# A change to a kernel

A Trainium2 kernel in raw Bass. Each change is traced through the code before it is run; then its result is given, and at the end why.

## The inputs

From the reference program:

~~~python
kernel_name = 'mk_prb_d1_jaxref_r8_49c55d'
_drawn_inputs = setup_inputs
def setup_inputs(seed: int=0):
    np.random.seed(seed)
    _w = jnp.asarray
    def _L0_attn_setup():
        import jax, jax.numpy as jnp
        import numpy as np
        D_MODEL = 256
        HEADS = 16
        HEAD_DIM = D_MODEL // HEADS
        key = jax.random.key(seed)
        k1, k2, k3 = jax.random.split(key, 3)
        B, S = (1, 256)
        x = jax.random.normal(k1, (B, S, D_MODEL), dtype=jnp.float32)
        Wqkv_w = jax.random.normal(k2, (D_MODEL + 2 * HEAD_DIM, D_MODEL), dtype=jnp.float32) * D_MODEL ** (-0.5)
        Wqkv_b = jnp.zeros((D_MODEL + 2 * HEAD_DIM,), dtype=jnp.float32)
        out_w = jax.random.normal(k3, (D_MODEL, D_MODEL), dtype=jnp.float32) * D_MODEL ** (-0.5)
        out_b = jnp.zeros((D_MODEL,), dtype=jnp.float32)
        return {'x': x, 'Wqkv_w': Wqkv_w, 'Wqkv_b': Wqkv_b, 'out_w': out_w, 'out_b': out_b}
    _L0_attn_in = _L0_attn_setup()
    def _L0_ffn_setup():
        import jax, jax.numpy as jnp
        import numpy as np
        D_MODEL = 256
        FFN_HIDDEN = 256
        N_EXPERTS = 16
        TOP_K = 4
        key = jax.random.key(seed)
        k1, k2, k3, k4, k5 = jax.random.split(key, 5)
        scale = 1.0 / np.sqrt(D_MODEL)
        x = jax.random.normal(k1, (2, 512, D_MODEL), dtype=jnp.float32)
        w_router = jax.random.normal(k2, (N_EXPERTS, D_MODEL), dtype=jnp.float32) * scale
        w_gate = jax.random.normal(k3, (N_EXPERTS, D_MODEL, FFN_HIDDEN), dtype=jnp.float32) * scale
        w_up = jax.random.normal(k4, (N_EXPERTS, D_MODEL, FFN_HIDDEN), dtype=jnp.float32) * scale
        w_down = jax.random.normal(k5, (N_EXPERTS, FFN_HIDDEN, D_MODEL), dtype=jnp.float32) * (1.0 / np.sqrt(FFN_HIDDEN))
        return {'x': x, 'w_router': w_router, 'w_gate': w_gate, 'w_up': w_up, 'w_down': w_down}
    _L0_ffn_in = _L0_ffn_setup()
    _d = {'L0_attn_x': _L0_attn_in['x'], 'L0_attn_Wqkv_w': _L0_attn_in['Wqkv_w'], 'L0_attn_Wqkv_b': _L0_attn_in['Wqkv_b'], 'L0_attn_out_w': _L0_attn_in['out_w'], 'L0_attn_out_b': _L0_attn_in['out_b'], 'L0_ffn_w_router': _L0_ffn_in['w_router'], 'L0_ffn_w_gate': _L0_ffn_in['w_gate'], 'L0_ffn_w_up': _L0_ffn_in['w_up'], 'L0_ffn_w_down': _L0_ffn_in['w_down']}
    _x0 = _d['L0_attn_x']
    _d['L0_attn_x'] = jax.random.normal(jax.random.fold_in(jax.random.key(seed), 1), (8, 256, 256), dtype=_x0.dtype)
    del _x0
    return _d
def setup_inputs(seed=0):
    import zlib
    import numpy as np
    out = dict(_drawn_inputs(seed))
    spreads = {'L0_attn_Wqkv_b': (0.0, 0.1), 'L0_attn_out_b': (0.0, 0.1)}
    factors = {}
    for name, (base, spread) in spreads.items():
        noise = np.random.default_rng([zlib.crc32(name.encode()), seed]).standard_normal(out[name].shape)
        drawn = base * np.exp(spread * noise) if base else spread * noise
        out[name] = jnp.asarray(drawn.astype(out[name].dtype))
    for name, factor in factors.items():
        out[name] = (out[name] * factor).astype(out[name].dtype)
    return out
~~~

## The kernel

This version passes the check below. Parts that the changes do not touch are left out, as marked.

~~~python
from contextlib import ExitStack
import concourse.bass as bass
from concourse import mybir
ALU = mybir.AluOpType
ACT = mybir.ActivationFunctionType
AX = mybir.AxisListType
F32 = mybir.dt.float32
F32R = mybir.dt.float32r
BF16 = mybir.dt.bfloat16
I32 = mybir.dt.int32
U32 = mybir.dt.uint32
F16 = mybir.dt.float16
P = 128
TOP_K = 4
# ... lines 15 to 18 left out
        self.eng, self.sem, self.n = eng, sem, 0
# ... lines 20 to 23 left out
def attention_and_experts(nc, x, wqkv, bqkv, wout, bout, wrouter, wgate, wup, wdown, out):
    B, S, D = x.shape
    E, _, F = wgate.shape
    T = B * S
    NT = T // P
    HD = (wqkv.shape[0] - D) // 2
    H = D // HD
    KC = D // P
    FC = F // P
# ... lines 33 to 38 left out
    NB = 12
    NHP = H // NU
    RING = 16
    YRING = 4
    KBUF = 3
    MT = (T * TOP_K + E * (P - 1)) // P
    TURNS, REST = MT // RING, MT % RING
    HOTS = 6
    MTE = MT + MT % 2
    assert (D, S, F, HD, E, KC, FC) == (2 * P, 2 * P, 2 * P, 16, 16, 2, 2) and T & (T - 1) == 0
# ... lines 49 to 52 left out
    xn_d = nc.dram_tensor("xn_d", (T, D + E), F32).ap()
    q_d = nc.dram_tensor("q_d", (2 * B, 2, KC, P, HALF), F32).ap()
    k_d = nc.dram_tensor("k_d", (2, HD, T), F32).ap()
    odd_d = nc.dram_tensor("odd_d", (T, D), F32).ap()
    with ExitStack() as ctx:
        def sb(name, shape, dt=F32):
            return ctx.enter_context(nc.sbuf_tensor(name, shape, dt))
        def sem(name):
            return ctx.enter_context(nc.semaphore(name))
        bank = ctx.enter_context(nc.psum_tensor("bank", [P, 8, 512], F32))
        with nc.sbuf_tensor("early", [P, (E - 4) * KC * 2 * F], F32) as early:
            with nc.sbuf_tensor("qs_wgu", [P, 2, H, HALF], F32R) as qs_wgu:
                pass
        wgu = sb("wgu", [P, E * KC, 2 * F])
        wdn = sb("wdn", [P, E * FC, D])
        HOT_E = 8
        tables = wgu[:, HOT_E * KC:(HOT_E + 4) * KC, :].rearrange("p r f -> p (r f)")
# ... lines 70 to 75 left out
        xs = sb("xs", [P, NT, D])
        k_all = wdn[0:64, (E - 4) * FC:, :].rearrange("p r f -> p (r f)").bitcast(F32R)
# ... lines 78 to 82 left out
        out_buf = sb("out_buf", [P, 4 * D])
        ctx_n = out_buf[:, 0:2 * D].rearrange("p (a d) -> p a d", a=2)
        cxt = out_buf[:, 2 * D:].rearrange("p (a c t) -> p a c t", a=2, c=KC)
# ... lines 86 to 90 left out
        ident = sb("ident", [P, P])
# ... lines 92 to 95 left out
        fixed = sb("fixed", [P, NU * P + KC * D + KC * 48])
        after_q = fixed[:, 0:NU * P].rearrange("p (u k) -> p u k", u=NU)
        wqT = fixed[:, NU * P:NU * P + KC * D].rearrange("p (c d) -> p c d", c=KC)
        wvrkT = fixed[:, NU * P + KC * D:].rearrange("p (c e) -> p c e", c=KC)
        woT = sb("woT", [P, KC, D])
# ... lines 101 to 103 left out
        bo = sb("bo", [P, D])
# ... lines 105 to 124 left out
        slot_i = sb("slot_i", [P, NT, TOP_K], I32)
        slot_p = sb("slot_p", [P, NT, TOP_K], I32)
        slot_f = sb("slot_f", [P, NT, TOP_K])
        slot_pf = sb("slot_pf", [P, NT, TOP_K])
        slot_jf = sb("slot_jf", [P, NT, TOP_K], F16)
        iota_j = sb("iota_j", [P, MTE], F16)
        iota_p = sb("iota_p", [P, P])
        row_no = sb("row_no", [P, NT])
        tile_no = sb("tile_no", [1, MT])
        tile_ge = sb("tile_ge", [1, MT, E], BF16)[:]
        tile_ef = sb("tile_ef", [1, MT])
        tile_e = sb("tile_e", [1, MT], I32)
        slots = sb("slots", [P, MT], I32)
        get_row = sb("get_row", [P, MT], I32)
        WORK = 32 * 256
        with nc.sbuf_tensor("qs_late", [P, 2, 2, H, HALF], F32R) as qs_late:
            pass
        late = sb("late", [P, WORK])
        qs = [qs_wgu[:], qs_late[:, 0], qs_late[:, 1]]
        def carve(region, spans, at=0):
            found = []
            for n in spans:
                found.append(region[:, at:at + n])
                at += n
            assert at <= region.shape[1]
            return found
        QBUF = 3
        v_qhl, v_xnT, v_xn, v_kv = carve(early, [QBUF * 2 * KC * GW, 2 * KC * GW, 2 * GT * D, 2 * 2 * GW])
        xn = v_xn.rearrange("p (b u d) -> p b u d", b=2, u=GT)
        xnT = v_xnT.rearrange("p (b c t) -> p b c t", b=2, c=KC)
        qhl = v_qhl.bitcast(F32R).rearrange("p (b a m t) -> p b a m t", b=QBUF, a=2, m=KC)
        khl = v_kv[32:48, :].bitcast(F32R).rearrange("p (b a t) -> p b a t", b=2, a=2)
        vr = v_kv[0:32, :].rearrange("p (b a t) -> p b a t", b=2, a=2)[:, :, 0]
        v_wn, v_wo = carve(pt[:].rearrange("p a u q -> p (a u q)"), [KC * D + D, KC * D])
# ... lines 159 to 164 stand in the diff
                     ks[:, (B - 2) % KBUF].bitcast(F32).rearrange("p v k -> p (v k)")):
            xg += carve(home, [D + E] * (RING // 4))
        xT = v_xT.rearrange("p (b c t) -> p b c t", b=2, c=KC)
        hh = v_h.rearrange("p (b f) -> p b f", b=2)
        hT = v_hT.rearrange("p (b c t) -> p b c t", b=2, c=FC)
        ys = v_y.rearrange("p (r d) -> p r d", r=YRING)
        x_in = [sem(f"x_in{g}") for g in range(NG)]
        w_in = sem("w_in")
        b_in = sem("b_in")
        wo_in = sem("wo_in")
        bo_in = sem("bo_in")
        experts_in = sem("experts_in")
        masks = sem("masks")
        consts = sem("consts")
        w_ps = sem("w_ps")
        w_act = sem("w_act")
        bias_scaled = sem("bias_scaled")
        var_ready = sem("var_ready")
        std_ready = sem("std_ready")
        dve_ln = sem("dve_ln")
        scaled = sem("scaled")
        xn_ready = sem("xn_ready")
        xb_ready = sem("xb_ready")
        xn_stored = [sem(f"xn_stored{b}") for b in range(2)]
        xT_ps = sem("xT_ps")
        xT_act = sem("xT_act")
        xT_dve = sem("xT_dve")
        proj_ps = sem("proj_ps")
        vr_ready = sem("vr_ready")
        kh_ready = sem("kh_ready")
        kl_ready = sem("kl_ready")
        qh_ready = sem("qh_ready")
        ql_ready = sem("ql_ready")
        q_stored = [sem(f"q_stored{g}") for g in range(NG)]
# ... lines 199 to 210 left out
        place_ps = sem("place_ps")
        route_ready = sem("route_ready")
        tile_e_ready = sem("tile_e_ready")
        coef_ready = sem("coef_ready")
        coef_stored = sem("coef_stored")
        slots_cast = sem("slots_cast")
        hot_p_ready = sem("hot_p_ready")
        hot_j_ready = sem("hot_j_ready")
        rows_written = sem("rows_written")
        list_ps = sem("list_ps")
        rows_ready = sem("rows_ready")
        q_in = [[sem(f"q_in{b}{h}") for h in range(2)] for b in range(3)]
        k_ready = sem("k_ready")
        qs_padded = sem("qs_padded")
        p1_ps = sem("p1_ps")
        max_done = sem("max_done")
        max_joined = sem("max_joined")
        dve_mx = sem("dve_mx")
        nm_ps = sem("nm_ps")
        nm_ready = sem("nm_ready")
        m_in = [sem(f"m_in{b}") for b in range(3)]
        s_ps = sem("s_ps")
        exp_done = sem("exp_done")
        pv_ps = sem("pv_ps")
        ct_ready = sem("ct_ready")
        c_ps = sem("c_ps")
        rden_ready = sem("rden_ready")
        ctx_ready = sem("ctx_ready")
        t_ps = sem("t_ps")
        cxt_ready = sem("cxt_ready")
        o_ps = sem("o_ps")
        o_added = sem("o_added")
        gathered = [sem(f"gathered{r}") for r in range(RING)]
# ... lines 244 to 254 stand in the diff
        odd_zeroed = sem("odd_zeroed")
        merged = sem("merged")
        XT_BANK = [0, 6]
        LIST_AT = 2 * NB + 9
        LIST_EVERY = 2
        MAX_AHEAD = NB + 2 * NU
        CHOICE_PARTS = [(0, 2), (2, 4)]
        COUNT_AT = (0, 10)
        N_W = 4
        N_EXP = 3 * B
        block = ctx.enter_context(nc.Block())
        def ctx_bank(b, qt):
            return 0 if (b, qt) == (B - 1, 1) else 6
        def out_bank(b, qt):
            return 1 if (b, qt) == (B - 1, 1) else 7
        def tiles_on(r):
            return TURNS + (r < REST)
        def listed_at(step):
            t, left = divmod(step - LIST_AT, LIST_EVERY)
            return t if left == 0 and 0 <= t < NT else None
        def block_of(n):
            half, kt, u = ((0, 0), (1, 0), (1, 1))[n // NU] + (n % NU,)
            return half, u, (NU + 1 + u if kt else NU if half else u)
        @block.sync
        def _(sp):
            def load_x(g):
                sp.dma_start(xs[:, g * GT:(g + 1) * GT, :],
                             x_rows[g * GW:(g + 1) * GW, :].rearrange("(u p) d -> p u d", p=P)
                             ).then_inc(x_in[g], 16)
            def column(bias):
                return bias.rearrange("(p a) -> p a", a=1)
            load_x(0)
            sp.dma_start(wq_nat, wqkv[0:D, :].rearrange("(m p) d -> p m d", p=P)).then_inc(w_in, 16)
            sp.dma_start(wvrk_nat[0:16, :], wqkv[D + HD:D + 2 * HD, :]).then_inc(w_in, 16)
            sp.dma_start(wvrk_nat[16:32, :], wrouter).then_inc(w_in, 16)
            sp.dma_start(wvrk_nat[32:48, :], wqkv[D:D + HD, :]).then_inc(w_in, 16)
# ... lines 291 to 295 left out
            sp.dma_start(bvrk[0:16, :], column(bqkv[D + HD:D + 2 * HD])).then_inc(b_in, 16)
            sp.dma_start(bvrk[32:48, :], column(bqkv[D:D + HD])).then_inc(b_in, 16)
# ... lines 298 to 312 left out
            def store_xn(g):
                sp.wait_ge(xn_ready, GT * (g + 1))
                sp.dma_start(xn_d[g * GW:(g + 1) * GW, 0:D].rearrange("(u p) d -> p u d", p=P), xn[:, g % 2]
# ... lines 316 to 348 left out
            def zero_odd(part):
# ... lines 350 to 352 left out
                sp.dma_start(rows.rearrange("(u p) d -> p u d", p=P), zeros.unsqueeze(1).to_broadcast([P, NT // 2, D])
                             ).then_inc(odd_zeroed, 16)
            zero_odd(0)
            for b in range(B - 1):
                if b and b + 2 < B:
                    sp.wait_ge(s_ps, b * NB)
                    load_q(b + 2, 1)
                load_m(b + 1)
                if b + 3 < B:
                    sp.wait_ge(s_ps, b * NB + NU)
                    load_q(b + 3, 0)
                if b == 1:
                    sp.wait_ge(coef_ready, 2)
                    sp.dma_start(xn_d[:, D:D + E].rearrange("(t p) e -> p t e", p=P), logits[:]).then_inc(coef_stored, 16)
# ... lines 367 to 375 left out
        def _(pool):
# ... lines 377 to 379 left out
            for t in (ident, ident_b):
                const(pool.memset(t[:, :], 0.0))
            for t in (ident, ident_b):
                const(pool.affine_select(out=t[:, :], in_=t[:, :], compare_op=ALU.not_equal, fill=1.0, base=0,
# ... lines 384 to 387 left out
            const(pool.affine_select(out=from_q[:], in_=from_q[:], compare_op=ALU.is_ge, fill=0.0, base=-64,
                               pattern=[[-1, QC]], channel_multiplier=1))
            const(pool.affine_select(out=after_q[:], in_=after_q[:], compare_op=ALU.not_equal, fill=MASKED, base=63,
                               pattern=[[-QC, NU], [1, P]], channel_multiplier=-1))
            const(pool.affine_select(out=below[:], in_=below[:], compare_op=ALU.is_ge, fill=0.0, base=-1,
# ... lines 393 to 398 left out
            const(pool.iota(iota_e[:], [[1, E]], base=0, channel_multiplier=0,
                      allow_small_or_imprecise_dtypes=True))
            const(pool.iota(row_no[:], [[P, NT]], base=1, channel_multiplier=1, allow_small_or_imprecise_dtypes=True))
            const(pool.iota(iota_p[:], [[1, P]], base=0, channel_multiplier=0, allow_small_or_imprecise_dtypes=True))
            const(pool.iota(tile_no[:], [[1, MT]], base=0, channel_multiplier=0,
                      allow_small_or_imprecise_dtypes=True))
            const(pool.affine_select(out=after_q[:], in_=after_q[:], compare_op=ALU.is_ge, fill=MASKED, base=95 * P * P + QC,
# ... lines 406 to 413 left out
            def from_rows(buf):
                for half in range(2):
                    for h in range(0, H, H // 4):
                        pool.tensor_copy(qs[buf][64:96, half, h:h + H // 4].rearrange("p h (u q) -> p (h u) q", q=QC),
# ... lines 418 to 425 left out
            def copy_k(b):
                pool.wait_ge(k_all_in, 64 if b < 2 else 128 if b < 4 else 192)
                if b >= KBUF:
                    pool.wait_ge(s_ps, (b - KBUF + 1) * NB)
# ... lines 430 to 452 left out
            def weigh_choices(part):
# ... lines 454 to 456 left out
                pool.tensor_tensor(logits[:, ts], probs[:, ts], wide(rowstat[:, ts].unsqueeze(2)), ALU.mult
                                   ).then_inc(coef_ready, 1)
            shift_logits(0)
            for g in range(1, NG):
                add_bias(g)
            pool.wait_ge(xb_ready, NT)
            copy_k(2)
            pool.wait_ge(k_ready, 6)
            weigh_choices(0)
            shift_logits(1)
            weigh_choices(1)
            pool.wait_ge(coef_ready, 2)
            copy_k(3)
            copy_k(4)
            pool.wait_ge(k_ready, 10)
            pool.wait_ge(route_ready, 1)
            pool.tensor_copy(slot_pf[:], slot_p[:]).then_inc(slots_cast, 1)
            pool.wait_ge(slots_cast, 1)
            COPIES = {5: 5, 11: 6}
            for t in range(NT):
                if t in COPIES:
                    pool.wait_ge(hot_p_ready, TOP_K * t)
                    copy_k(COPIES[t])
                    pool.wait_ge(k_ready, 2 * COPIES[t] + 2)
                if t >= HOTS:
                    pool.wait_ge(list_ps, t - HOTS + 1)
                for c in range(TOP_K):
                    pool.tensor_scalar(hot_p[:, t % HOTS, c], iota_p[:], slot_pf[:, t, c:c + 1], None, ALU.is_equal
                                       ).then_inc(hot_p_ready, 1)
            pool.wait_ge(hot_p_ready, TOP_K * NT)
            copy_k(7)
            pool.wait_ge(k_ready, 2 * B)
            pool.wait_ge(coef_stored, 16)
            pool.wait_ge(rows_ready, 1)
            last_row = pool.to_reg(T - 1)
            def gather(j):
# ... lines 493 to 499 stand in the diff
            def send(j):
                pool.wait_ge(y_ready, j + 1)
                if j == 0:
                    pool.wait_ge(base_stored, 32)
                elif j == 1:
                    pool.wait_ge(odd_zeroed, 32)
                else:
                    pool.wait_ge(y_sent[(j - 2) % YRING], 16 * ((j - 2) // YRING + 1))
                pool.indirect_dma_start(
                    odd_d if j % 2 else out_rows, bass.IndirectOffsetOnAxis(ap=slots[:, j:j + 1], axis=0), ys[:, j % YRING, :], None,
                    bounds_check=last_row, oob_is_err=False, compute_op=ALU.add).then_inc(y_sent[j % YRING], 16)
            for j in range(RING):
                gather(j)
            have = RING
            for j in range(MT):
                send(j)
                while have < min(MT, RING + (j + 1) * 6 // 7):
                    gather(have)
                    have += 1
            for r in range(RING):
                pool.wait_ge(gathered[r], 16 * tiles_on(r))
            for r in range(YRING):
                pool.wait_ge(y_sent[r], 16 * ((MT - r + YRING - 1) // YRING))
            long_rows = "(r a) d -> r (a d)"
            pool.dma_start(out_rows.rearrange(long_rows, a=8), odd_d.rearrange(long_rows, a=8), accum_op=ALU.add,
                           max_dma_last_dim=8192
                           ).then_inc(merged, 16)
        @block.tensor
        def _(pe):
            pe.wait_ge(masks, 4)
            pe.wait_ge(w_in, 16 * N_W)
            for c in range(KC):
                for m in range(KC):
                    last = pe.transpose(bank[:, 6, c * D + m * P:c * D + (m + 1) * P],
                                        wq_nat[:, m, c * P:(c + 1) * P], ident[:, :])
            last.then_inc(w_ps, 1)
            for c in range(KC):
                last = pe.transpose(bank[:, 5, c * 48:(c + 1) * 48], wvrk_nat[0:48, c * P:(c + 1) * P],
                                    ident[0:48, 0:48])
            last.then_inc(w_ps, 1)
            def transpose_x(g):
                if g == 1:
                    pe.wait_ge(w_act, 2)
                for u in range(GT):
                    pe.wait_ge(xn_ready, GT * g + u + 1)
                    for c in range(KC):
                        t = pe.transpose(bank[:, XT_BANK[g % 2] + c, u * P:(u + 1) * P], xn[:, g % 2, u, c * P:(c + 1) * P],
                                         ident[:, :])
# ... lines 548 to 552 left out
            def scores_for_max(b, n):
                N = b * NB + n
# ... lines 555 to 565 left out
            def project(g):
# ... lines 567 to 571 left out
                for c in range(KC):
                    mm = pe.matmul(bank[0:48, 2, :], wvrkT[:, c, :], xnT[:, g % 2, c, :],
                                   start=(c == 0), stop=(c == KC - 1))
                mm.then_inc(proj_ps, 1)
                if g < NG - 1:
                    transpose_x(g + 1)
                for m in range(KC):
# ... lines 579 to 583 left out
                    for c in range(KC):
                        mm = pe.matmul(bank[:, 3 + m, :], wqT[:, c, m * P:(m + 1) * P], xnT[:, g % 2, c, :],
                                       start=(c == 0), stop=(c == KC - 1))
                    mm.then_inc(proj_ps, 1)
            transpose_x(0)
            pe.wait_ge(w_act, 2)
            for g in range(NG):
# ... lines 591 to 594 left out
                for u in range(GT):
                    t = pe.transpose(bank[:, 5, u * 32:(u + 1) * 32], vr[:, g % 2, u * P:(u + 1) * P],
                                     ident[0:32, 0:32])
                t.then_inc(vrT_ps, 1)
            pe.wait_ge(wo_in, 16)
            for c in range(KC):
                for m in range(KC):
                    last = pe.transpose(bank[:, 6, c * D + m * P:c * D + (m + 1) * P],
                                        wo_nat[:, m, c * P:(c + 1) * P], ident[:, :])
            last.then_inc(w_ps, 1)
            def transpose_max(b):
# ... lines 606 to 608 left out
                pe.transpose(bank[:, 7, 0:P], pmax[:, b % 2].rearrange("p a h u -> p (a h u)"), ident[:, :]).then_inc(nm_ps, 1)
            def scores(b, n):
                N = b * NB + n
# ... lines 612 to 616 left out
                pe.matmul(bank[:, 3 + N % 2, :], k, q, start=True, stop=True).then_inc(s_ps, 1)
            def weigh_v(b, g):
# ... lines 619 to 624 left out
                for j in range(4):
                    mm = pe.matmul(bank[32 * j:32 * j + 32, 5, :], v_all[:, 2 * b + kt, :], weights[:, j],
                                   start=(kt == 0), stop=(g != 1), skip_group_check=True)
                mm.then_inc(pv_ps, 1)
            def context(b, qt):
# ... lines 630 to 634 left out
                for h in range(NHP):
                    t = pe.transpose(bank[:, ctx_bank(b, qt), h * P:(h + 1) * P], ct[:, qt, h, :], ident[:, :])
                t.then_inc(c_ps, 1)
            def transpose_context(b, qt):
# ... lines 639 to 642 left out
                for c in range(KC):
                    t = pe.transpose(bank[:, out_bank(b, qt), c * P:(c + 1) * P], ctx_n[:, qt, c * P:(c + 1) * P], ident[:, :])
                t.then_inc(t_ps, 1)
            def project_out(b, qt):
                pe.wait_ge(cxt_ready, 2 * b + qt + 1)
                for c in range(KC):
                    mm = pe.matmul(bank[:, out_bank(b, qt), D:2 * D], cxt[:, qt, c, :], woT[:, c, :], start=(c == 0),
                                   stop=(c == KC - 1))
                mm.then_inc(o_ps, 1)
            def list_rows(t):
                pe.wait_ge(hot_p_ready, TOP_K * (t + 1))
                pe.wait_ge(rows_written, t + 1)
                for c in range(TOP_K):
                    mm = pe.matmul(bank[:, 2, 0:MTE], hot_p[:, t % HOTS, c], hot_j[:, t % HOTS, c],
                                   start=(t == 0 and c == 0), stop=(t == NT - 1 and c == TOP_K - 1), skip_group_check=True)
                mm.then_inc(list_ps, 1)
            def ahead(b, s):
                n = b * NB + s + MAX_AHEAD
                if n < B * NB:
                    scores_for_max(n // NB, n % NB)
            def batch(b):
                for s in range(NB):
                    ahead(b, s)
                    scores(b, s)
                    if listed_at(b * NB + s) is not None:
                        list_rows(listed_at(b * NB + s))
# ... lines 669 to 686 left out
                    if s == 8:
                        context(b, 0)
                    if s == 9:
                        weigh_v(b, 1)
            def count_choices():
                pe.wait_ge(masks, 21 + 4 * KBUF)
                pe.wait_ge(chosen_ready, len(CHOICE_PARTS))
                pe.wait_ge(vr_ready, NG)
                pe.wait_ge(kl_ready, NG)
                flat = chosen[:].rearrange("p t e -> p (t e)")
                wide = (NT + 1) * E
                pe.matmul(bank[:, 2, 0:wide], below[:, :], flat, start=True, stop=False, skip_group_check=True)
                for d in range(1, NT + 1):
                    mm = pe.matmul(bank[:, 2, d * E:wide], ones_b[:, :], flat[:, 0:wide - d * E], start=False,
                                   stop=(d == NT), skip_group_check=True)
                mm.then_inc(place_ps, 1)
            for n in range(NB // 3, NB):
                scores_for_max(0, n)
            for n in range(MAX_AHEAD - NB):
                scores_for_max(1, n)
                if n == 1:
                    transpose_max(0)
            pe.wait_ge(vl_ready, NG)
            pe.wait_ge(ql_ready, KC * NG)
            for b in range(B):
                batch(b)
            transpose_context(B - 1, 0)
            project_out(B - 1, 0)
            pe.wait_ge(experts_in, 16 * N_EXP)
            pe.wait_ge(tile_e_ready, 1)
            def tile_xT(j, r, came):
                pe.wait_ge(gathered[r], came)
                for c in range(KC):
                    t = pe.transpose(bank[:, 7, c * P:(c + 1) * P], xg[r][:, c * P:(c + 1) * P], ident[:, :])
# ... lines 721 to 759 stand in the diff
                if u == 1:
                    transpose_context(B - 1, 1)
                if u == 2:
                    project_out(B - 1, 1)
            weigh_v(B - 1, 2)
            pe.wait_ge(o_added, 2 * B - 1)
            tile_xT(0, 0, 16)
            tiles(0, 0, True)
# ... lines 768 to 779 stand in the diff
                ts = slice(g * GT, (g + 1) * GT)
                act.wait_ge(var_ready, g + 1)
                act.activation(std0[:, ts], var_e[:, ts], ACT.Sqrt).then_inc(std_ready, 1)
            def normalise(g):
                act.wait_ge(scaled, g + 1)
                if g >= 2:
                    act.wait_ge(xT_ps, 2 * (g - 1))
                    act.wait_ge(xn_stored[g % 2], 16 * (g // 2))
                for u in range(GT):
                    t = g * GT + u
                    act.activation(xn[:, g % 2, u, :], xs[:, t, :], ACT.Identity, bias=shift[:, t:t + 1],
                                   scale=rstd[:, t:t + 1]).then_inc(xn_ready, 1)
            def exp_tops(part):
                ts = slice(CHOICE_PARTS[part][0] * GT, CHOICE_PARTS[part][1] * GT)
                act.wait_ge(tops_shifted, part + 1)
                act.activation(top_x[:, ts], top_x[:, ts], ACT.Exp).then_inc(tops_exped, 1)
            def exp_logits(part):
                ts = slice(CHOICE_PARTS[part][0] * GT, CHOICE_PARTS[part][1] * GT)
                act.wait_ge(shifted, part + 1)
                act.activation(probs[:, ts], logits[:, ts], ACT.Exp).then_inc(exped, 1)
            def keep_xT(g):
                act.wait_ge(xT_ps, 2 * g + 1)
                if g >= 2:
                    act.wait_ge(proj_ps, 3 * (g - 1))
                act.activation(xnT[:, g % 2, 0, :], bank[:, XT_BANK[g % 2], :], ACT.Copy).then_inc(xT_act, 1)
            root(0)
            act.wait_ge(w_ps, 2)
            act.activation(wvrkT.rearrange("p c e -> p (c e)"), bank[:, 5, 0:KC * 48],
                           ACT.Copy).then_inc(w_act, 1)
            normalise(0)
            act.activation(wqT.rearrange("p c (m d h) -> p (c m) h d", m=KC, d=HD),
                           bank[:, 6, :].rearrange("p (m h d) -> p m h d", m=KC * KC, d=HD), ACT.Copy,
                           scale=QSCALE).then_inc(w_act, 1)
# ... lines 813 to 817 left out
            for g in range(NG):
# ... lines 819 to 841 left out
                act.activation(v_all[:, g * GT:(g + 1) * GT, 0:HD], vl[:, :, 0:HD], ACT.Copy)
                act.activation(logits[:, g * GT:(g + 1) * GT, :], vl[:, :, HD:HD + E], ACT.Copy
# ... lines 844 to 850 left out
            act.activation(woT[:].rearrange("p c e -> p (c e)"), bank[:, 6, :], ACT.Copy).then_inc(w_act, 1)
# ... lines 852 to 855 left out
            def exp_scores(b, n):
                N = b * NB + n
                G = N // NU
                act.wait_ge(s_ps, N + 1)
# ... lines 860 to 862 left out
            def keep_context(b, qt):
# ... lines 864 to 866 left out
                act.activation(ct[:, qt].rearrange("p h t -> p (h t)"), bank[:, 5, :], ACT.Copy).then_inc(ct_ready, 1)
            def keep_cxt(b, qt):
                act.wait_ge(t_ps, 2 * b + qt + 1)
                act.activation(cxt[:, qt].rearrange("p c t -> p (c t)"), bank[:, out_bank(b, qt), 0:D], ACT.Copy
                               ).then_inc(cxt_ready, 1)
            def load_experts(b, which):
                src = (wgate, wup, wdown)[which][bass.ds(b * (E // B), E // B)].rearrange("e (c p) f -> p (e c) f", p=P)
                rows = bass.ds(b * (E // B * KC), E // B * KC)
# ... lines 875 to 881 left out
                if b >= B - 2:
                    if which == 2:
                        act.wait_ge(k_ready, 2 * B)
                    else:
                        act.wait_ge(s_ps, NB * (B - 1))
                dst = wdn[:, rows, :] if which == 2 else wgu[:, rows, which * F:(which + 1) * F]
                act.dma_start(dst, src).then_inc(experts_in, 16)
            def write_rows(t):
                act.wait_ge(hot_j_ready, t + 1)
                act.activation(hot_j[:, t % HOTS], hot_j[:, t % HOTS], ACT.Copy, scale=row_no[:, t:t + 1]
                               ).then_inc(rows_written, 1)
            def batch(b):
                for s in range(NB):
                    exp_scores(b, s)
                    if (b, s) == (0, 5):
                        exp_tops(1)
                    if (b, s) == (0, 8):
                        exp_logits(1)
                    if listed_at(b * NB + s + 2) is not None:
                        write_rows(listed_at(b * NB + s + 2))
                    if b < 4 and s in (7, 9, 11):
                        load_experts(b, s // 2 - 3)
                    if b in (4, 5) and s == 5:
                        load_experts(b, 2)
                    if b == 5 and s in (7, 9):
                        load_experts(4, s // 9)
                    if b == B - 2 and s in (0, 2):
                        load_experts(5, s // 2)
                    if b == B - 2 and s in (7, 9):
                        load_experts(B - 2 + s // 9, 2)
                    if b == B - 1 and s < 4:
                        load_experts(B - 2 + s // 2, s % 2)
                    if b:
                        if s == 1:
                            keep_cxt(b - 1, 0)
                        if s == 2:
                            keep_context(b - 1, 1)
                        if s == 9:
                            keep_cxt(b - 1, 1)
                    if s == 6:
                        keep_context(b, 0)
# ... lines 923 to 928 stand in the diff
            def tile_xT(j, buf):
# ... lines 930 to 940 stand in the diff
                    tile_silu(j, u % 2)
                    if not (n == REST and u == n - 1):
# ... lines 943 to 959 stand in the diff
            def measure(g):
                ts = slice(g * GT, (g + 1) * GT)
                for t in range(ts.start, ts.stop):
                    dve.wait_ge(x_in[g], 16)
                    last = dve.bn_stats(stats[:, t, :], xs[:, t, :])
                ln(last)
                for t in range(ts.start, ts.stop):
                    last = dve.bn_aggr(mv[:, t, :], stats[:, t, :])
                ln(last)
                dve.tensor_scalar(var_e[:, ts], mv[:, ts, 1], LN_EPS, None, ALU.add).then_inc(var_ready, 1)
            def scale(g):
                ts = slice(g * GT, (g + 1) * GT)
                dve.wait_ge(std_ready, g + 1)
                ln(dve.reciprocal(rstd[:, ts], std0[:, ts]))
                ln(dve.tensor_tensor(rstd[:, ts], rstd[:, ts], var_e[:, ts], ALU.mult))
                ln(dve.tensor_tensor(rstd[:, ts], rstd[:, ts], std0[:, ts], ALU.add))
                ln(dve.tensor_scalar(rstd[:, ts], rstd[:, ts], 0.5, None, ALU.mult))
                ln(dve.reciprocal(rstd[:, ts], rstd[:, ts]))
                dve.scalar_tensor_tensor(out=shift[:, ts], in0=mv[:, ts, 0], scalar=-1.0, in1=rstd[:, ts],
                                         op0=ALU.mult, op1=ALU.mult).then_inc(scaled, 1)
            def keep_xT(g):
                dve.wait_ge(xT_ps, 2 * g + 2)
                if g >= 2:
                    dve.wait_ge(proj_ps, 3 * (g - 1))
                dve.tensor_copy(xnT[:, g % 2, 1, :], bank[:, XT_BANK[g % 2] + 1, :]).then_inc(xT_dve, 1)
            measure(0)
            scale(0)
            measure(1)
            keep_xT(0)
            scale(1)
            dve.wait_ge(b_in, 64)
            dve.tensor_scalar(bq_s[:, :], bq[:, :], QSCALE, None, ALU.mult).then_inc(bias_scaled, 1)
            measure(2)
# ... lines 993 to 995 left out
            def top_logits(part):
                start, stop = part_of(part)
                dve.wait_ge(vl_ready, stop // GT)
                for t in range(start, stop):
                    last = dve.max(top_w[:, t, :], logits[:, t, :])
                rt(last)
            def top_experts(start, stop):
                for t in range(start, stop):
                    last = dve.max_index(top_e[:, t, :], top_w[:, t, :], logits[:, t, :])
                rt(last)
# ... lines 1006 to 1021 left out
            def join_choices(part):
                start, stop = part_of(part)
                with nc.allow_low_precision(reason="each sum is 0 or 1"):
# ... lines 1025 to 1032 left out
            def row_max(b, n):
                N = b * NB + n
# ... lines 1035 to 1082 left out
            def expert_slots():
                dve.wait_ge(exped, len(CHOICE_PARTS))
                dve.wait_ge(coef_ready, len(CHOICE_PARTS))
                rt(dve.tensor_scalar(first_row[:, :], first_row[:, :], float(P), None, ALU.mult))
                rt(dve.tensor_tensor(probs[:], bank[:, 2, 0:NT * E].rearrange("p (t e) -> p t e", t=NT),
                                     first_row[:].unsqueeze(1).to_broadcast([P, NT, E]), ALU.add))
            def choice_slots(part):
                dve.wait_ge(xn_stored[1], 32)
                for k in range(2 * part, 2 * part + 2):
                    last = dve.tensor_tensor(cells[:, :, k, :], onehot[:, :, k, :], probs[:], ALU.mult)
                rt(last)
# ... lines 1094 to 1103 left out
            def tile_experts():
                rt(dve.tensor_tensor(tile_ge, tile_no[:].unsqueeze(2).to_broadcast([1, MT, E]),
                                     end[0:1].unsqueeze(1).to_broadcast([1, MT, E]), ALU.is_ge))
                rt(dve.tensor_reduce(tile_ef[:], tile_ge, AX.X, ALU.add))
                dve.tensor_scalar(tile_e[:], tile_ef[:], float(E - 1), None, ALU.min).then_inc(tile_e_ready, 1)
            def join_max(b):
                dve.wait_ge(max_done, NB * (b + 1))
# ... lines 1111 to 1119 left out
            def normalise_context(b, qt):
# ... lines 1121 to 1124 left out
                dve.tensor_tensor(ctx_n[:, qt].rearrange("p (h v) -> p h v", h=H), c[:, :, 0:HD],
                                  rden[:, qt, :].unsqueeze(2).to_broadcast([P, H, HD]), ALU.mult
                                  ).then_inc(ctx_ready, 1)
            def add_out(b, qt):
# ... lines 1129 to 1131 left out
                dve.tensor_tensor(tile, tile, bank[:, out_bank(b, qt), D:2 * D], ALU.add).then_inc(o_added, 1)
# ... lines 1133 to 1180 left out
            def batch(b):
                for s in range(NB):
                    if listed_at(b * NB + s + 4) is not None:
                        mark_tiles(listed_at(b * NB + s + 4))
                    if s == 6 and b < B - 1:
                        split_max(b + 1)
                    n = b * NB + s + MAX_AHEAD
                    if n < B * NB:
                        row_max(n // NB, n % NB)
                    if s == 3 and b < B - 1:
                        join_max(b + 1)
                    if b < 3:
                        route(b, s)
                    if b == 5 and s == 9:
                        dve.wait_ge(list_ps, NT)
                        rt(dve.tensor_scalar(slots[:, :], bank[:, 2, 0:MT], -1.0, None, ALU.add))
                        rt(dve.tensor_scalar(slots[:, :], slots[:, :], 2 * T - 1, None, ALU.bitwise_and))
                        dve.tensor_scalar(get_row[:, :], slots[:, :], T - 1, None, ALU.bitwise_and
                                          ).then_inc(rows_ready, 1)
                    if b:
                        if s == 4:
                            add_out(b - 1, 0)
                        if s == 6:
                            normalise_context(b - 1, 1)
                        if s == 11:
                            add_out(b - 1, 1)
                    if s == 10:
                        normalise_context(b, 0)
            for n in range(NB // 3, NB):
                row_max(0, n)
            join_max(0)
            split_max(0)
            sum_tops(0)
            for n in range(MAX_AHEAD - NB):
                row_max(1, n)
            for b in range(B):
                if b == B - 1:
                    tile_experts()
# ... lines 1219 to 1250 stand in the diff
def kernel(**inputs):
    import numpy as _np
    import concourse.bacc as _bacc
    from concourse import mybir as _mybir
    from concourse.bass_utils import run_bass_kernel_spmd as _run
    nc = _bacc.Bacc("TRN2", target_bir_lowering=False, num_devices=1)
    arrays, args = {}, []
    for name in _INS:
        a = _np.ascontiguousarray(inputs[name])
        arrays[f"in_{name}_dram"] = a
        args.append(nc.dram_tensor(f"in_{name}_dram", a.shape, _mybir.dt.from_np(a.dtype), kind="ExternalInput").ap())
    for i, (shape, dtype) in enumerate(_OUTS):
        dt = _mybir.dt.from_np(_np.dtype(dtype))
        args.append(nc.dram_tensor(f"out_{i}_dram", shape, dt, kind="ExternalOutput").ap())
    attention_and_experts(nc, *args)
    r = _run(nc, [arrays], core_ids=[0])
    return r.results[0]["out_0_dram"]
~~~

## The check

Each version is built for the chip and then run in the instruction-level simulator with its race detector on. The run must end, and the outputs must be finite and agree with the reference within bounds. A version can fail by a data race, a semaphore race, a deadlock, NaN or inf, wrong values, a read of memory that it has not written, or a refusal by the build. The simulator fills memory that was never written with NaN and refuses most reads of bytes that still belong to an earlier tile. The race detector takes semaphore waits and drains, with what follows from them, as order. Queue order serves between TensorE's matmuls and transposes, except in the row-tile case below; on another engine it does not order a compute instruction's write after an earlier compute instruction's read, whatever the distance. It also counts as data races, when nothing orders them, two engines on one PSUM bank and 32-partition quadrant, reads included; two matmuls from different row tiles of one tiling mode into one bank and quadrant; and two Pool instructions in which different Q7 cores both read or both write the same 16 partitions, the cores being counted from each operand's start partition. A wait on an engine's compute instruction covers its earlier compute instructions. Most reads of SBUF or PSUM bytes last written under another tensor's name are refused, padding included.

## Change 1, to the kernel above

~~~diff
--- before.py
+++ after.py
@@ -159,6 +159,7 @@
         wq_nat = v_wn[:, 0:KC * D].rearrange("p (m d) -> p m d", m=KC)
         wvrk_nat = v_wn[:, KC * D:KC * D + D]
         wo_nat = v_wo.rearrange("p (m d) -> p m d", m=KC)
+        wst = late[:, 0:2 * KC * 2 * F].rearrange("p (b c f) -> p b c f", b=2, c=KC)
         v_xg, v_xT, v_h, v_hT, v_y = carve(late, [NU * (D + E), 2 * D, 2 * F, 2 * F, YRING * D], at=WORK // 2)
         xg = []
         for home in (fixed[:], v_xg, ks[:, (B - 3) % KBUF].bitcast(F32).rearrange("p v k -> p (v k)"),
@@ -244,11 +245,10 @@
         y_sent = [sem(f"y_sent{r}") for r in range(YRING)]
         xgT_ps = sem("xgT_ps")
         xgT_ready = sem("xgT_ready")
+        w_staged = sem("w_staged")
         gu_ps = sem("gu_ps")
         silu_ready = sem("silu_ready")
         h_ready = sem("h_ready")
-        hT_ps = sem("hT_ps")
-        hT_ready = sem("hT_ready")
         dn_ps = sem("dn_ps")
         y_ready = sem("y_ready")
         base_stored = sem("base_stored")
@@ -493,7 +493,7 @@
                 if RING // 4 <= j < RING:
                     pool.wait_ge(s_ps, NB * (B - 2) + 2 * (j - RING // 4))
                 if j >= RING:
-                    pool.wait_ge(h_ready, j - RING + 1)
+                    pool.wait_ge(y_ready, j - RING + 1)
                 pool.indirect_dma_start(
                     xg[j % RING], None, xn_d, bass.IndirectOffsetOnAxis(ap=get_row[:, j:j + 1], axis=0),
                     bounds_check=last_row, oob_is_err=False).then_inc(gathered[j % RING], 16)
@@ -721,39 +721,33 @@
                 t.then_inc(xgT_ps, 1)
             def expert(j):
                 return pe.value_load(tile_e[0:1, bass.ds(j, 1)], min_val=0, max_val=E - 1)
-            def tile_gate_up(j, buf, e):
+            def tile_gate_up(j, buf):
                 pe.wait_ge(xgT_ready, j + 1)
-                for c in range(KC):
-                    mm = pe.matmul(bank[:, 2 + buf, :], xT[:, buf, c, :],
-                                   wgu[:, bass.ds(e * KC + c, 1), :], start=(c == 0), stop=(c == KC - 1))
+                pe.wait_ge(w_staged, j + 1)
+                for f in range(2 * FC):
+                    for c in range(KC):
+                        mm = pe.matmul(bank[:, 2 + buf, f * P:(f + 1) * P],
+                                       wst[:, buf, c, f * P:(f + 1) * P], xT[:, buf, c, :],
+                                       start=(c == 0), stop=(c == KC - 1))
                 mm.then_inc(gu_ps, 1)
-            def tile_hT(j, buf):
+            def tile_down(j, buf, e):
                 pe.wait_ge(h_ready, j + 1)
-                for c in range(FC):
-                    t = pe.transpose(bank[:, 6, c * P:(c + 1) * P], hh[:, buf, c * P:(c + 1) * P], ident[:, :])
-                t.then_inc(hT_ps, 1)
-            def tile_down(j, buf, e):
-                pe.wait_ge(hT_ready, j + 1)
                 for c in range(FC):
                     mm = pe.matmul(bank[:, 4 + buf, 0:D], hT[:, buf, c, :],
                                    wdn[:, bass.ds(e * FC + c, 1), :], start=(c == 0), stop=(c == FC - 1))
                 mm.then_inc(dn_ps, 1)
             def tiles(base, turn, first, n=RING):
-                es = {}
                 for u in range(n):
                     j = base + u
-                    es[u] = expert(j)
-                    tile_gate_up(j, u % 2, es[u])
-                    if not (first and u < 2) and u < 2:
-                        es[u - 2] = expert(j - 2)
+                    if not (first and u == 0):
+                        e = expert(j - 1)
+                    tile_gate_up(j, u % 2)
                     if not (n == REST and u == n - 1):
                         tile_xT(j + 1, (u + 1) % RING, turn * 16 + (32 if u == RING - 1 else 16))
-                    if not (first and u < 2):
-                        tile_down(j - 2, u % 2, es[u - 2])
+                    if not (first and u == 0):
+                        tile_down(j - 1, (u + 1) % 2, e)
                     if first:
                         last_output(u)
-                    if not (first and u == 0):
-                        tile_hT(j - 1, (u + 1) % 2)
             def last_output(u):
                 if u == 0:
                     context(B - 1, 1)
@@ -768,12 +762,7 @@
             with pe.Fori(1, TURNS) as i:
                 tiles(i * RING, i, False)
             tiles(TURNS * RING, TURNS, False, REST)
-            e0, e1 = expert(MT - 2), expert(MT - 1)
-            pe.wait_ge(y_ready, MT - 3)
-            tile_down(MT - 2, MT % 2, e0)
-            tile_hT(MT - 1, (MT - 1) % 2)
-            pe.wait_ge(y_ready, MT - 2)
-            tile_down(MT - 1, (MT - 1) % 2, e1)
+            tile_down(MT - 1, (MT - 1) % 2, expert(MT - 1))
         @block.scalar
         def _(act):
             def root(g):
@@ -923,6 +912,12 @@
             for b in range(B):
                 batch(b)
             keep_cxt(B - 1, 0)
+            def stage_weights(j, buf, last):
+                e = act.value_load(tile_e[0:1, bass.ds(j, 1)], min_val=0, max_val=E - 1)
+                if last is not None:
+                    act.wait_ge(gu_ps, last)
+                act.activation(wst[:, buf].rearrange("p c f -> p (c f)"),
+                               wgu[:, bass.ds(e * KC, KC), :].rearrange("p c f -> p (c f)"), ACT.Copy).then_inc(w_staged, 1)
             def tile_silu(j, buf):
                 act.wait_ge(gu_ps, j + 1)
                 act.activation(hh[:, buf, :], bank[:, 2 + buf, 0:F], ACT.Silu).then_inc(silu_ready, 1)
@@ -930,11 +925,6 @@
                 act.wait_ge(xgT_ps, j + 1)
                 act.activation(xT[:, buf].rearrange("p c t -> p (c t)"), bank[:, 7, 0:D], ACT.Copy
                                ).then_inc(xgT_ready, 1)
-            def tile_y(j, r, sent):
-                act.wait_ge(dn_ps, j + 1)
-                if sent is not None:
-                    act.wait_ge(y_sent[r], sent)
-                act.activation(ys[:, r, :], bank[:, 4 + r % 2, 0:D], ACT.Copy).then_inc(y_ready, 1)
             def tiles(base, turn, first, n=RING):
                 for u in range(n):
                     j = base + u
@@ -943,17 +933,15 @@
                         tile_xT(j + 1, (u + 1) % 2)
                     if first and u == 1:
                         keep_cxt(B - 1, 1)
-                    if not (first and u < 2):
-                        r = (u - 2) % YRING
-                        tile_y(j - 2, r, None if first and u - 2 < YRING else turn * (RING // YRING * 16) + (u - 2) // YRING * 16)
+                    if not (n == REST and u >= n - 2):
+                        stage_weights(j + 2, u % 2, j + 1)
             keep_context(B - 1, 1)
             tile_xT(0, 0)
+            stage_weights(1, 1, None)
             tiles(0, 0, True)
             with act.Fori(1, TURNS) as i:
                 tiles(i * RING, i, False)
             tiles(TURNS * RING, TURNS, False, REST)
-            for j in (MT - 2, MT - 1):
-                tile_y(j, j % YRING, 16 * (j // YRING))
         @block.vector
         def _(dve):
             ln = Steps(dve, dve_ln)
@@ -1219,32 +1207,34 @@
                 batch(b)
             add_out(B - 1, 0)
             dve.wait_ge(tile_e_ready, 1)
-            def tile_h(j, r):
-                buf = r % 2
+            def tile_h(j, buf):
+                dve.wait_ge(silu_ready, j + 1)
+                dve.tensor_tensor(hT[:, buf].rearrange("p c t -> p (c t)"), hh[:, buf, :], bank[:, 2 + buf, F:2 * F], ALU.mult
+                                  ).then_inc(h_ready, 1)
+            def tile_y(j, r, sent):
                 e = dve.value_load(tile_e[0:1, bass.ds(j, 1)], min_val=0, max_val=E - 1)
-                dve.wait_ge(silu_ready, j + 1)
-                dve.scalar_tensor_tensor(out=hh[:, buf, :], in0=hh[:, buf, :],
-                                         scalar=xg[r][:, bass.ds(e + D, 1)],
-                                         in1=bank[:, 2 + buf, F:2 * F], op0=ALU.mult, op1=ALU.mult
-                                         ).then_inc(h_ready, 1)
-            def tile_hT(j, buf):
-                dve.wait_ge(hT_ps, j + 1)
-                dve.tensor_copy(hT[:, buf].rearrange("p c t -> p (c t)"), bank[:, 6, 0:F]).then_inc(hT_ready, 1)
-            def tiles(base, first, n=RING):
+                dve.wait_ge(dn_ps, j + 1)
+                if sent is not None:
+                    dve.wait_ge(y_sent[r % YRING], sent)
+                dve.tensor_scalar(ys[:, r % YRING, :], bank[:, 4 + r % 2, 0:D], xg[r][:, bass.ds(e + D, 1)], None, ALU.mult
+                                  ).then_inc(y_ready, 1)
+            def tiles(base, turn, first, n=RING):
                 for u in range(n):
-                    tile_h(base + u, u)
+                    tile_h(base + u, u % 2)
                     if first:
                         if u == 0:
                             normalise_context(B - 1, 1)
                         if u == 2:
                             add_out(B - 1, 1)
                     if not (first and u == 0):
-                        tile_hT(base + u - 1, (u + 1) % 2)
-            tiles(0, True)
+                        sent = (u - 1) // YRING * 16
+                        tile_y(base + u - 1, (u - 1) % RING,
+                               None if first and u - 1 < YRING else turn * (RING // YRING * 16) + sent)
+            tiles(0, 0, True)
             with dve.Fori(1, TURNS) as i:
-                tiles(i * RING, False)
-            tiles(TURNS * RING, False, REST)
-            tile_hT(MT - 1, (MT - 1) % 2)
+                tiles(i * RING, i, False)
+            tiles(TURNS * RING, TURNS, False, REST)
+            tile_y(MT - 1, (MT - 1) % RING, (MT - 1) // YRING * 16)
 _INS = ['L0_attn_x', 'L0_attn_Wqkv_w', 'L0_attn_Wqkv_b', 'L0_attn_out_w', 'L0_attn_out_b',
         'L0_ffn_w_router', 'L0_ffn_w_gate', 'L0_ffn_w_up', 'L0_ffn_w_down']
 _OUTS = [((8, 256, 256), 'float32')]
~~~

### Trace

1. The diff in order.
   - `wst`: new view of `late` columns 0..2047, split as two buffers of 2×512 floats.
   - Semaphores: `w_staged` added, `hT_ps` and `hT_ready` removed.
   - `gather`: reuse waits on `y_ready` instead of `h_ready`.
   - PE: `tile_gate_up` takes `wst` as stationary operand and writes transposed results to bank `2 + buf`. `tile_hT` is gone. `tile_down` trails by one tile.
   - Act: `stage_weights` is added and `tile_y` removed, with new calls in `tiles` and before it.
   - DVE: `tile_h` writes `hT`; `tile_y` scales bank `4 + r % 2` into `ys`.

2. Constants. T = 8·256 = 2048 and E = 16, so MT = (8192 + 2032) // 128 = 79, TURNS = 4, REST = 15. The tiles are 0..78. The last section has base 64 and n = 15.

3. Layout of the new gate/up. The stationary operand `wst[:, buf, c, f*P:(f+1)*P]` is d by f and the moving `xT[:, buf, c, :]` is d by token, so the output is f by token in columns f·128 of one bank. Chunks 0..1 are gate and 2..3 are up. Does `start` on chunk 1 harm chunk 0? The Trainium skill's PSUM page says it clears written-bits over the bank, not data; chunk 0's accumulation is already finished, so its values stay. `hh * bank[F:2F]` is therefore h transposed, as `tile_down` expects in `hT`. The routing coefficient moves to the token-major output, per partition, which is equivalent.

4. Is staging ordered after the expert loads and `tile_e`? Act itself prints no wait on `experts_in` or `tile_e_ready` here. `stage_weights(1, 1, None)` follows `tile_xT(0, 0)`, which waits `xgT_ps` >= 1. PE raises that in its `tile_xT(0, 0, 16)`, after `pe.wait_ge(experts_in, 16 * N_EXP)` and `pe.wait_ge(tile_e_ready, 1)`. The order follows transitively, so both reads are safe.

5. Does `wst` overwrite live queries? `qs[1]` is `qs_late[:, 0]`, in the storage `late` takes over. The three q buffers (`q_in` has three) put batch 7 at 7 % 3 = 1, so `qs[1]` may be live until the end. Act's `exp_scores(7, 11)` waits `s_ps` >= 96, after the last score matmul, before any staging write. `v_xg` and its neighbours begin at `WORK // 2` = 4096, beyond column 2047. No overlap in time or space.

6. Who writes `wst[:, 0]` before tile 0? Act's order after the batches is `keep_cxt(B - 1, 0)`, `keep_context(B - 1, 1)`, `tile_xT(0, 0)`, `stage_weights(1, 1, None)`, `tiles(0, 0, True)`.
   - The prologue stages expert of tile 1 into buffer 1: columns 1024..2047. `w_staged` becomes 1.
   - Trip u = 0 does `tile_silu(0, 0)` and then `stage_weights(2, 0, 1)`. Its write to buffer 0 is behind `gu_ps` >= 1.
   - No call `stage_weights(0, ...)` appears. The act tile section is fully printed between the listing and the diff, and the function is defined only there.

7. PE at tile 0: `tile_gate_up(0, 0)` waits `xgT_ready` >= 1 and `w_staged` >= 1. The second is met by tile 1's staging. It then reads `wst[:, 0, c, ...]`, `late` columns 0..1023. The only printed holder of those bytes before is `qs_late`, through `qs[1]`; batches 1, 4 and 7 use that buffer by step 5's rotation. No printed line writes those columns under the name `late` before this read. The check refuses most reads of bytes last written under another tensor's name, and any never written are NaN. This read is reached on every schedule.

8. The later counts, supposing that read went through. Tile j waits `w_staged` >= j + 1, while the (j+1)th increment belongs to tile j + 1. Tile 1 waits 2, met by `stage_weights(2, 0, 1)`. A middle tile 40 waits 41, met by staging tile 41, issued in act's trip 39. In the last section the guard `u >= n - 2` skips u = 13 and 14, so the last staged tile is 64 + 12 + 2 = 78. Increments total 78 (tiles 1..78). Tile 78 waits 79: a hang, though much later than step 7.

9. Buffer reuse in the pipeline.
   - `wst` buffer j % 2 is rewritten by staging of j + 2 after `gu_ps` >= j + 1: closed.
   - `xT` buffer (j+1) % 2 is written after act's `tile_silu(j)` waited `gu_ps` j + 1: closed.
   - Bank 2 + j % 2: before `tile_gate_up(j)` PE ran `tile_down(j - 2)`, waiting `h_ready` j - 1, which follows the silu too: closed. The same wait protects `hh`.
   - `hT` buffer j % 2: DVE's `tile_y(j - 2)` waited `dn_ps` j - 1 before `tile_h(j)`: closed.
   - Bank 4 + (j-1) % 2: `tile_down(j - 1)` waits `h_ready` j, whose producer follows DVE's `tile_y(j - 3)`: closed.

10. `ys` and `xg` reuse. `tile_y(4)` in turn 0 at u = 5 waits `y_sent[0]` >= 16. In turn 1 at u = 0, tile 15 has `sent` = (-1) // 4 · 16 = -16, so the wait is 64 - 16 = 48, three earlier sends on slot 3 (tiles 3, 7, 11): correct. The final call waits 78 // 4 · 16 = 304 on slot 2, nineteen earlier sends: correct. `gather(j)` now waits for `tile_y(j - 16)`, the last reader of `xg`: correct.

11. Operand legality. Act copies SBUF to SBUF in fp32; DVE has one PSUM tensor input in `tile_h` and one in `tile_y`, within the Trainium skill's limit of one. The gate/up matmul outputs are 128 fp32 columns inside one bank. No build refusal is seen.

12. Forecast. Two faults come from the same missing staging: tile 0 reads `wst[:, 0]` before it has been written as `late`, and tile 78 would wait for a 79th increment. The read comes first and is certain on every schedule, so a refused read is expected, with the hang behind it.

Verdict before the run: it reads memory that it has not written, or goes out of bounds (chance of passing: 2 in 100).

### Result

The version read memory that it had not written, or went out of bounds.

~~~text
RuntimeError: Attempt to read data for sbuf tensor late (id: 66) accessed memory that's potentially conflicting with
  - qs_late (line 140, 
~~~

## Trying a fix

Steps 6 to 8 found this fault. The message names `late` as the tensor read and `qs_late` as the conflicting one, and is cut after "line 140,". A repair must stage tile 0 into `wst[:, 0]` as the first of 79 increments, so that counts j + 1 fit.

~~~diff
--- before.py
+++ after.py
@@ -938,4 +938,5 @@
             keep_context(B - 1, 1)
             tile_xT(0, 0)
+            stage_weights(0, 0, None)
             stage_weights(1, 1, None)
             tiles(0, 0, True)
~~~

Buffer 0 is now written under `late` before `w_staged` reaches 1, and tile j's staging gives increment j + 1, up to 79 for tile 78. The new write follows `tile_xT(0, 0)`, hence the expert loads, `tile_e` and the last score matmul, so no race is expected. What remains is a fault that the refused read hid, such as a left-out user of the same `late` columns or a slot count in the moved `tile_y`. The printed counts agree, so a pass is likely. Chance of passing: 87 in 100.

The patched version passed the check.

The pass confirms that the refused read is gone and that 79 increments satisfy the last wait; the patched version was not run on a chip. The patch cures the fault: it adds the missing copy, no wait, and keeps the whole change. It gives up no printed overlap beyond one more Act copy ahead of tile 0's silu. No other printed place needs mending. The forecast's count of 79 holds.

## Why change 1 failed

The rule that decides the case comes from the check: most reads of bytes last written under another tensor's name are refused, this matmul's read of `wst` among them. A wait for a count does not tell whose increment met it, so it cannot stand in for the missing write. Before the change, `tile_gate_up` read `wgu` directly, after PE's wait on `experts_in`, and had no staging buffer to fill.

A chip would be harmed too, by the code's own count (not run): tile 0 would multiply by whatever `qs_late` left there, and since tiles 1 to 78 give only 78 increments, the last tile's wait for 79 could never be met.

The trace in hindsight. The forecast before the run was right. Steps 6 and 7 decided it and hold. Step 5's placing of batch 7 by "7 % 3 = 1" rests on left-out lines, since the use of `qs[b % 3]` is not printed; the finding needs only that `qs_late` held the bytes, which the message supports. Step 8's second fault was not reached by the failing run, and the patched version does not have it. The pass also fits the closings of steps 9 and 10.

To carry over. When a change stages operands ahead in a software pipeline, list which call fills each buffer for the first tiles and count the increments against the last wait; a `>= j + 1` wait can be met by another tile's staging.
